# State-space layer, mixture of experts and chained attention over eight batches

A Trainium2 kernel in raw Bass, and a series of changes to it. Each change is traced through the code, then its result is given.

The kernel writes one instruction queue per engine: SP moves data by DMA, and the tensor, scalar, vector and Pool engines compute. Phase a projects and convolves each batch, a single `tensor_tensor_scan` runs the state recurrence for all batches, phase b adds the expert mixture, phase c runs attention units in a ring of four, and phase f normalises and stores the result. In phases a, b and f a `staged` loop lets an engine work on several batches at once. Large scratch arrays `big` and `at` are reused by several phases, and matmul results pass through the PSUM tensors `bank_x`, `bank_s`, `bank_o` and `bank_m`. All order between engines comes from semaphore counts; the `now` and `before` waits expect one initial credit, which Pool adds in its `credit` loop.

## The inputs

The reference program's inputs, by name, type and shape:

~~~text
L0_attn_x: float32 [8, 512, 128]
L0_attn_ln_gamma: float32 [128]
L0_attn_ln_beta: float32 [128]
L0_attn_W_in: float32 [128, 512]
L0_attn_conv_w: float32 [256, 1, 4]
L0_attn_conv_b: float32 [256]
L0_attn_A_log: float32 [16]
L0_attn_B_mat: float32 [16, 256]
L0_attn_C_mat: float32 [256, 16]
L0_attn_D_vec: float32 [256]
L0_attn_Wd: float32 [256, 256]
L0_attn_bd: float32 [256]
L0_attn_W_out: float32 [256, 128]
L0_ffn_router_w: float32 [128, 8]
L0_ffn_router_b: float32 [8]
L0_ffn_expert_w: float32 [8, 128, 128]
L0_ffn_expert_b: float32 [8, 128]
L1_attn_w_Q: float32 [128, 128]
L1_attn_w_K: float32 [128, 128]
L1_attn_w_V: float32 [128, 128]
L1_ffn_ew: float32 [6, 3]
L1_ffn_act_w: float32 [6]
L1_ffn_We: float32 [20, 128, 128]
L1_ffn_be: float32 [20, 128]
L1_ffn_Wq: float32 [6, 128, 128]
L1_ffn_Wk: float32 [6, 128, 128]
L1_ffn_Wv: float32 [6, 128, 128]
L1_ffn_Wo: float32 [6, 128, 128]
L1_ffn_ln_g: float32 [128]
L1_ffn_ln_b: float32 [128]
~~~

## The kernel

This version passes the check below. Parts that the changes do not touch are left out, as marked.

~~~python
from contextlib import ExitStack
import concourse.bass as bass
from concourse import mybir
F32 = mybir.dt.float32
BF16 = mybir.dt.bfloat16
ACT = mybir.ActivationFunctionType
ALU = mybir.AluOpType
AX = mybir.AxisListType
P = 128
NB = 8
L = 512
D = 128
NT = L // P
DI = 256
NH = DI // P
NS = 16
KC = 4
NE = 8
NODES = 6
HU = 8
GH = 4
COL = 32
RING = 4
EPS_LN = 1e-5
EPS_NODE = 1e-6
TERMS_16 = [(0, 0), (0, 1), (0, 2), (1, 0), (1, 1), (2, 0)]
TERMS_8 = [(a, b) for a in range(3) for b in range(3)]
ROWS_TOP = 128
PK = ["WeQ", "WqP", "WeKT", "WkP", "WeVT", "Wv", "Wo"]
PKC = len(PK) * P + 3 + 4
WA = 3 * P + 2
WN = WA + 2 * P + 1
def need(e, sem, value):
    if isinstance(value, int) and value <= 0:
        return
    e.wait_ge(sem, value)
def build(nc, a):
    f = lambda name, shape: nc.dram_tensor(name, shape, F32).ap()
    w_d = f("w_d", (NODES, P, WN))
    dB_d = f("dB_d", (NB, NS, 2, L))
    hs_d = f("hs_d", (NB, NS, L))
    x2T_d, x2_d, x3_d = f("x2T_d", (NB, P, L)), f("x2_d", (NB, P, NT * D)), f("x3_d", (NB, P, NT * D))
    nodes_d = f("nodes_d", ((NODES + 1) * NB, P, L))
    with ExitStack() as ctx:
        def sb(name, shape, dt=F32):
            return ctx.enter_context(nc.sbuf_tensor(name, shape, dt))
        def sem(name):
            return ctx.enter_context(nc.semaphore(name))
        bank_x = ctx.enter_context(nc.psum_tensor("bank_x", [P, 2, 1024], F32))
        bank_s = ctx.enter_context(nc.psum_tensor("bank_s", [P, 2, 512], F32))
        bank_o = ctx.enter_context(nc.psum_tensor("bank_o", [P, 512], F32))
        bank_m = ctx.enter_context(nc.psum_tensor("bank_m", [P, 512], F32))
# ... lines 53 to 67 left out
        mean_w = sb("mean_w", [P, NS])
        rw = sb("rw", [P, NE])
        rb = sb("rb", [P, NE])
        rank = sb("rank", [P, NE])
        xw = sb("xw", [P, NE * D])
        xb = sb("xb", [NE, D])
        wc = sb("wc", [P, 3, P])
        lngb = sb("lngb", [P, 2, D])
        big = sb("big", [P, 30 * 1024])
        xs_all = big[:, 0:8192]
        sg_all = big[:, 8192:16384]
        qst = big[:, 0:8192].bitcast(BF16).rearrange("p (u h n) -> p u h n", u=RING, h=HU)
        kst = big[:, 8192:16384].bitcast(BF16).rearrange("p (u h n) -> p u h n", u=RING, h=HU)
        PT = big[:, 16384:24576].rearrange("p (k h c n) -> p k h c n", k=2, h=GH, c=2)
        wk = big[:, 16384:30720]
        at = sb("at", [P, 15 * 1024])
        o = [0]
        def cut(n):
            o[0] += n
            return at[:, o[0] - n:o[0]]
        st_qk = [cut(WA + 2 * L) for _ in range(2)]
        st_v = [cut(P + L) for _ in range(2)]
        st_o = [cut(P + 2)[:, 0:P + 1] for _ in range(2)]
        q_sb = [cut(L) for _ in range(RING)]
        qf, kf = cut(L), cut(L)
        qp = cut(3 * L // 2).bitcast(BF16).rearrange("p (t n) -> p t n", t=3)
        kp_ = cut(3 * L // 2).bitcast(BF16).rearrange("p (t n) -> p t n", t=3)
        ot_sb = cut(L)
        assert o[0] <= 15 * 1024, o
        atb = big[:, 24576:30720]
        o2 = [0]
        def cut2(n):
            o2[0] += n
            return atb[:, o2[0] - n:o2[0]]
        vaug = [cut2(NT * HU * COL).rearrange("p (c h m) -> p c h m", c=NT, h=HU) for _ in range(2)]
        ctx_sb = cut2(L)
        ctxT = cut2(L)
        no_sb = cut2(L)
        x2s = cut2(L)
        x3s = cut2(L)
        nm = cut2(32).rearrange("p (g n) -> p g n", g=2)
        mr = cut2(16)
        mp = cut2(24).bitcast(BF16)
        mT = cut2(64).bitcast(BF16)
        rec = cut2(16).rearrange("p (t h) -> p t h", t=NT)
        stt = cut2(NT * 6).rearrange("p (t s) -> p t s", t=NT)
        mv = cut2(NT * 2).rearrange("p (t s) -> p t s", t=NT)
        rs = cut2(NT)
        rs0 = cut2(NT)
# ... lines 117 to 164 left out
        S = {}
        credit = []
        def now(e, name, b, n=1, k=None):
            e.wait_ge(S[name], n * b + (n if k is None else k) + 1)
        def before(e, name, b, n=1):
            e.wait_ge(S[name], n * b + 1)
# ... lines 171 to 190 left out
        UC, U = 2 * NB, 2 * NB + NODES * NB
        QC, QU = UC // RING, U // RING
# ... lines 193 to 200 left out
        def at_(c, q, r):
            x = Kind()
            x.q, x.r = q + r // RING, r % RING
            x.u = RING * x.q + x.r
            if isinstance(q, int):
                if not 0 <= x.u < U:
                    return None
                c = kc if x.u < UC else kn
            x.c, x.un = c, x.u - UC
            x.b = 2 * x.q + x.r // 2
            x.half = x.r % 2
            x.turn = x.q - QC * c.node
            return x
# ... lines 214 to 243 left out
        def led_group(c, q, r, k):
            return (at_(c, q, r), 1) if k == 0 else (at_(c, q, r + 1), 0)
        def staged(e, body, depth):
            for b in range(depth - 1):
                body(b)
            with e.Fori(depth - 1, NB) as it:
                body(it)
            for b in range(NB, NB + depth - 1):
                body(b)
        def batch(b):
            return not isinstance(b, int) or 0 <= b < NB
        @block.sync
        def _(sp):
# ... lines 257 to 264 left out
            def row(t, i):
                return t[bass.ds(i, 1)].rearrange("o p n -> (o p) n")
            def when(*waits):
                for x, v in waits:
                    need(sp, x, v)
                    if not isinstance(v, int):
                        sp.sem_inc(passed, 1)
            def tokens(t, i):
                return t[bass.ds(i, 1)].rearrange("o (t p) d -> p (o t) d", p=P)
            def body(b):
                if batch(b):
                    when((S["a_hn"], b + 1))
                    sp.dma_start(xt, tokens(a["x"], b)).then_inc(S["a_x"], 16)
                if isinstance(b, int) and b == 0:
                    weights(first_weights, s_w)
                if isinstance(b, int) and b == 1:
                    weights(other_weights, s_w2)
                    sp.dma_start(pk_sb, a["pk"].rearrange("c p n -> p c n")).then_inc(S["p_in"], 16)
                b = b - 3
                if batch(b):
                    when((S["a_mb_ev"], b + 2))
                    for t, first in ((0, COL), (1, 0)):
                        sp.dma_start(dB_d[bass.ds(b, 1)][:, :, t, :].rearrange("o n l -> (o n) l"),
                                     dbx[first:first + NS, :]).then_inc(S["a_dB_out"], 16)
            staged(sp, body, 4)
            sp.wait_ge(S["a_dB_out"], 32 * NB + 1)
            sp.dma_start(db, dB_d.rearrange("b n t l -> (b n) t l")).then_inc(S["r_in"], 16)
            sp.wait_ge(S["r_hs"], 1)
            sp.dma_start(hs_d.rearrange("b n l -> (b n) l"), hs).then_inc(S["r_out"], 16)
            sp.wait_ge(S["r_out"], 16)
            def body(b):
                if batch(b):
                    when((S["b_mv"], b + 1), (S["b_c_ps"], 2 * b + 1))
                    sp.dma_start(xt, tokens(a["x"], b)).then_inc(S["b_x"], 16)
                    sp.dma_start(hsb, row(hs_d, b)).then_inc(S["b_hs"], 16)
                if isinstance(b, int) and b == 0:
                    sp.wait_ge(S["p_ev"], 2)
                    sp.dma_start(w_d.rearrange("c p n -> p c n"), po_sb).then_inc(S["p_out"], 16)
                b = b - 2
                if batch(b):
                    when((S["b_x2"], b + 2))
                    sp.dma_start(row(x2_d, b), x2w).then_inc(S["b_out"], 16)
                    when((S["b_x2T_ev"], b + 2))
                    sp.dma_start(row(x2T_d, b), x2Tw).then_inc(S["b_outT"], 16)
            staged(sp, body, 3)
            sp.wait_ge(S["b_out"], 16 * NB + 1)
            sp.wait_ge(S["b_outT"], 16 * NB + 1)
            sp.wait_ge(S["p_out"], 16)
            sp.wait_ge(S["c_ones"], 3)
            def load_qk(x):
                if x is None:
# ... lines 316 to 318 left out
                if x.c.node:
                    when((S["c_store"], 16 * (x.un + 1)))
                    sp.dma_start(t[:, 0:WA], row(w_d, x.un // NB)[:, 0:WA]).then_inc(done, 16)
                    sp.dma_start(t[:, WA:WA + L], row(nodes_d, x.un)).then_inc(done, 16)
                    sp.dma_start(t[:, WA + L:WA + 2 * L], row(nodes_d, (x.un // 40) * NB + x.un % NB)).then_inc(done, 16)
                else:
                    sp.dma_start(t[:, WA:WA + L], row(x2T_d, x.u // 2)).then_inc(done, 16)
            def load_v(x):
                if x is None:
# ... lines 328 to 330 left out
                if x.c.node:
                    when((S["c_store"], 16 * (x.un + 1)))
                    sp.dma_start(t[:, 0:P], row(w_d, x.un // NB)[:, WA:WA + P]).then_inc(done, 16)
                    sp.dma_start(t[:, P:P + L], row(nodes_d, ((x.un // NB + 1) // 2) * NB + x.un % NB)).then_inc(done, 16)
                else:
                    sp.dma_start(t[:, P:P + L], row(x2T_d, x.u // 2)).then_inc(done, 16)
            def load_o(x):
# ... lines 338 to 340 left out
                when((S["c_wo_ev"], x.un - 1))
                sp.dma_start(st_o[x.half], row(w_d, x.un // NB)[:, WA + P:WN]).then_inc(S[f"c_o{x.half}"], 16)
            def stack(x):
                if x is None:
# ... lines 345 to 382 left out
            def body(c, q, r):
                load_qk(at_(c, q, r + 4))
                load_v(at_(c, q, r + 2))
                load_x2(at_(c, q, r))
                store(at_(c, q, r - 1))
                load_o(at_(c, q, r + 1))
                stack(at_(c, q, r + 3))
                store_x3(at_(c, q, r - 1))
            units(sp, body)
            store(at_(kn, QU - 1, RING - 1))
            sp.wait_ge(S["c_store"], 16 * (NB + NODES * NB))
            sp.wait_ge(S["c_x3out"], 16 * NB)
            def body(b):
                if batch(b):
                    when((S["f_tT_ps"], b + 1))
                    sp.dma_start(no_sb, row(nodes_d, b + NODES * NB)).then_inc(S["f_n_in"], 16)
                b = b - 1
                if batch(b):
                    when((S["f_z"], b + 1))
                    sp.dma_start(x2s, row(x3_d, b)).then_inc(S["f_x3_in"], 16)
                b = b - 1
                if batch(b):
                    when((S["f_y"], b + 2))
                    sp.dma_start(tokens(a["out"], b), x3s.rearrange("p (t d) -> p t d", t=NT)).then_inc(S["f_out"], 16)
# ... lines 407 to 409 left out
        def _(pool):
            for x in credit:
                pool.sem_inc(x, 1)
            pool.memset(ident[:, :], 0.0).then_inc(s_id, 1)
            pool.memset(identb[:, :], 0.0).then_inc(s_id, 1)
            pool.memset(half[:, :], -0.5).then_inc(s_c, 1)
            pool.memset(eps_ln[:, :], EPS_LN).then_inc(s_c, 1)
            pool.memset(eps_node[:, :], EPS_NODE).then_inc(s_c, 1)
            pool.memset(mean_w[:, :], 1.0 / DI).then_inc(s_c, 1)
            pool.memset(cbuf[:, :, 0:KC], 0.0).then_inc(s_c, 1)
            for e_ in range(NE):
                pool.memset(rank[:, e_:e_ + 1], float(NE - e_)).then_inc(s_c, 1)
            pool.wait_ge(s_id, 2)
            for m in (ident, identb):
                pool.affine_select(out=m[:, :], in_=m[:, :], compare_op=ALU.not_equal, fill=1.0, base=0,
                                   pattern=[[-1, P]], channel_multiplier=1).then_inc(s_id, 1)
            pool.wait_ge(s_c, 5 + NE)
            def rstd(mv_, t0, t1, eps, ready, link, done):
                pool.wait_ge(*ready)
                pool.tensor_tensor(t0, mv_[:, :, 1], eps, ALU.add).then_inc(link[0], 1)
                pool.wait_ge(*link)
                pool.tensor_tensor(t1, t0, half[:, :], ALU.pow).then_inc(done, 1)
            with pool.Fori(0, NB) as b:
                rstd(mva, rsa0, rsa, eps_ln[:, :], (S["a_mv"], b + 2), (S["a_rs_link"], b + 2), S["a_rs"])
            def body(b):
                if batch(b):
                    rstd(mva, rsa0, rsa, eps_ln[:, :], (S["b_mv"], b + 2), (S["b_rs_link"], b + 2), S["b_rs"])
                b = b - 1
                if batch(b):
                    rstd(mvb, rsb0, rsb, eps_ln[:, :], (S["b_mv2"], b + 2), (S["b_rs2_link"], b + 2), S["b_rs2"])
            staged(pool, body, 2)
            pool.wait_ge(S["b_x2T_ev"], NB + 1)
            pool.wait_ge(S["b_out"], 16 * NB + 1)
            pool.wait_ge(S["b_outT"], 16 * NB + 1)
            pool.memset(kst[64:P, :, :, :], 1.0).then_inc(S["c_ones"], 1)
            for j in range(2):
                pool.wait_ge(S["c_ones"], j + 1)
                pool.memset(vaug[j], 1.0).then_inc(S["c_ones"], 1)
            pool.wait_ge(S["c_ones"], 3)
            def in_parts(src, dst, base, done, n):
                pool.tensor_copy(dst[:, 0, :], src).then_inc(S["c_pool"], 1)
# ... lines 451 to 479 left out
            def body(c, q, r):
                residual_rstd(at_(c, q, r - 1))
                split(at_(c, q, r + 3))
            units(pool, body)
            def body(b):
                if batch(b - 1):
                    rstd(mv2, rs20, rs2, eps_ln[:, :], (S["f_mv2"], b + 1), (S["f_rs2_link"], b + 1), S["f_rs2"])
                if batch(b):
                    rstd(mv, rs0, rs, eps_node[:, :], (S["f_mv"], b + 2), (S["f_rs_link"], b + 2), S["f_rs"])
            staged(pool, body, 2)
        @block.scalar
        def _(act):
# ... lines 492 to 495 left out
            def body(b):
                b0, b1, b2 = b, b - 1, b - 2
                if batch(b2):
                    now(act, "a_z_ev", b2, NH)
                    before(act, "a_sp", b2)
                    act.activation(ab, rl, ACT.Abs).then_inc(S["a_ab"], 1)
                    now(act, "a_ab", b2, 2, 1)
                    act.activation(ab, ab, ACT.Exp, scale=-1.0).then_inc(S["a_ab"], 1)
                    now(act, "a_ab", b2, 2)
                    act.activation(ab, ab, ACT.Ln, bias=1.0).then_inc(S["a_ln"], 1)
                if batch(b0):
                    now(act, "a_hT_ps", b0)
                    before(act, "a_win_ps", b0)
                    act.activation(hT, bank_m[:, :], ACT.Identity, bias=gb[:, 1:2], scale=gb[:, 0:1]).then_inc(S["a_hT_ev"], 1)
                if batch(b1):
                    now(act, "a_yh", b1)
                    now(act, "a_g_ev", b1)
                    act.activation(tg, yh, ACT.Tanh).then_inc(S["a_th"], 1)
                if batch(b0):
                    now(act, "a_win_ps", b0)
                    before(act, "a_yh", b0)
                    act.activation(cbuf[:, :, KC:KC + L], bx0.rearrange("p (h n) -> p h n", h=NH), ACT.Copy).then_inc(S["a_xs_ev"], 1)
                    before(act, "a_xs", b0)
                    act.activation(tg, bx1.rearrange("p (h n) -> p h n", h=NH), ACT.Tanh, scale=0.5).then_inc(S["a_tg"], 1)
                if batch(b2):
                    now(act, "a_mb_ps", b2)
                    before(act, "a_dB_out", b2, 32)
                    act.activation(dbx[0:NS, :], bank_o[0:NS, :], ACT.Copy)
                    act.activation(dbx[COL:COL + NS, :], bank_o[COL:COL + NS, :], ACT.Copy).then_inc(S["a_mb_ev"], 1)
            staged(act, body, 3)
            act.wait_ge(S["r_in"], 16)
            act.wait_ge(S["r_A"], 2)
            act.activation(hn, db[:, 0, :], ACT.Exp, scale=aneg[:, 1:2]).then_inc(S["r_dA"], 1)
            def scale(b, t):
                now(act, "b_e_ps", b, NT, t + 1)
                need(act, S["b_red"], NT * b + t)
                for e_ in range(NE):
                    i = act.activation(scaled[t % 2][:, e_, :], bank_x[:, t % 2, e_ * D:(e_ + 1) * D], ACT.Identity, scale=lgm[:, t, e_:e_ + 1])
                i.then_inc(S["b_sc"], 1)
            def body(b):
                b1, b2 = b - 1, b - 2
                if batch(b1):
                    now(act, "b_xT_ps", b1)
                    before(act, "b_e_ps", b1, NT)
                    act.activation(hT, bank_m[:, :], ACT.Copy).then_inc(S["b_xT_ev"], 1)
                    now(act, "b_lg", b1)
                    before(act, "b_mg", b1)
                    for t in range(NT):
                        act.activation(lge[:, t, :], lg[:, t, :], ACT.Exp, bias=nmx[:, t:t + 1],
                                       accum_out=sm[:, t:t + 1]).then_inc(S["b_ex"], 1)
                    now(act, "b_mg", b1)
                    scale(b1, 0)
                    now(act, "b_mgT_ps", b1)
                    before(act, "b_yb_ps", b1)
                    act.activation(mgT, bank_m[0:NE, :], ACT.Copy).then_inc(S["b_mgT_ev"], 1)
                    for t in range(1, NT):
                        scale(b1, t)
                if batch(b2):
                    now(act, "b_x2T_ps", b2)
                    before(act, "b_outT", b2, 16)
                    act.activation(x2Tw, bank_m[:, :], ACT.Copy).then_inc(S["b_x2T_ev"], 1)
            staged(act, body, 3)
            def ev_qT(x):
# ... lines 559 to 564 left out
            def ev_kh(x):
# ... lines 566 to 568 left out
                if x.c.node:
                    need(act, S["c_sp"], 2 * x.u - 1)
                    act.activation(kf, bank_m[:, :], ACT.Identity, bias=st_qk[x.half][:, 3 * P + 1:WA]).then_inc(S["c_kf_ev"], 1)
                else:
                    need(act, S["c_sp"], 2 * x.u)
# ... lines 574 to 581 left out
            def ev_v(x):
# ... lines 583 to 586 left out
                act.activation(vaug[x.half][:, :, :, 0:x.c.hd],
                               bank_m[:, 0:NT * x.c.np_].rearrange("p (k h m) -> p k h m", k=NT, h=HU), ACT.Copy).then_inc(S["c_v_ev"], 1)
            def ev_m(x, k):
                if x is None:
                    return
                G = 2 * x.u + k
# ... lines 593 to 597 left out
            def ev_pv(x, k):
                if x is None:
                    return
                G = 2 * x.u + k
                need(act, S["c_pv_ps"], 2 * G + 2)
                need(act, S["c_ot_ps"], G)
                act.activation(ot_sb, bank_o[:, :], ACT.Copy).then_inc(S["c_pv_ev"], 1)
            def ev_cT(x):
                x = only(x, True)
# ... lines 607 to 618 left out
            def exp(x, k, i):
                G = 2 * x.u + k
# ... lines 621 to 631 left out
            def body(c, q, r):
                x, last, ahead = at_(c, q, r), at_(c, q, r - 1), at_(c, q, r + 3)
                for k in range(2):
                    for i in range(8):
                        exp(x, k, i)
                        if i == paced(x, 1, 3):
                            ev_pv(*((last, 1) if k == 0 else (x, 0)))
                        if i == paced(x, 5, 4):
                            ev_m(*led_group(c, q, r, k))
                        if k == 0:
                            if i == paced(x, 2, 7):
                                ev_v(at_(c, q, r + 1))
                            if i == 6:
                                ev_cT(last)
                        else:
                            if i == 2:
                                ev_qT(ahead)
                                ev_kh(only(ahead, False))
                            if i == 6:
                                ev_kh(only(ahead, True))
                            if i == 7:
                                ev_qh(ahead)
                                ev_x3T(last)
# ... lines 655 to 663 left out
        def _(pe):
# ... lines 665 to 667 left out
            def body(b):
                b0, b1, b2 = b, b - 1, b - 2
                if batch(b0):
                    now(pe, "a_hn", b0)
                    before(pe, "a_hT_ev", b0)
                    for t in range(NT):
                        mm = pe.transpose(bank_m[:, t * P:(t + 1) * P], hn[:, t * P:(t + 1) * P], ident[:, :])
                    mm.then_inc(S["a_hT_ps"], 1)
                    now(pe, "a_hT_ev", b0)
                    before(pe, "a_xs_ev", b0)
                    before(pe, "a_g_ev", b0)
                    for j in range(2 * NH):
                        mm = pe.matmul(sec(bank_x[:, j // NH, :], j % NH), w_in[:, j * P:(j + 1) * P], hT, start=True, stop=True)
                    mm.then_inc(S["a_win_ps"], 1)
                if batch(b2):
                    now(pe, "a_sp", b2)
                    before(pe, "a_mb_ev", b2)
                    for k in range(NH):
                        pe.matmul(bank_o[COL:COL + NS, :], mean_w[:, :], rl[:, k, :], start=(k == 0), stop=(k == NH - 1))
                        mm = pe.matmul(bank_o[0:NS, :], bmt[:, k, :], xs_at(b2, k), start=(k == 0), stop=(k == NH - 1))
                    mm.then_inc(S["a_mb_ps"], 1)
                if batch(b1):
                    now(pe, "a_xs", b1)
                    before(pe, "a_z_ev", b1, NH)
                    for h in range(NH):
                        for k in range(NH):
                            mm = pe.matmul(bank_s[:, h, :], wd[:, k, h * P:(h + 1) * P], xs_at(b1, k),
                                           start=(k == 0), stop=(k == NH - 1))
                    mm.then_inc(S["a_z_ps"], 1)
            staged(pe, body, 3)
            pe.wait_ge(S["p_in"], 16)
            pe.wait_ge(s_w2, 16 * N_W2)
            pe.wait_ge(S["a_g_ev"], NB + 1)
            pe.wait_ge(S["a_z_ev"], NH * NB + 1)
            for c in range(NODES):
                pe.matmul(bx0[:, c * P:(c + 1) * P], wv(c, "WeKT"), wv(c, "WkP"), start=True, stop=True)
                pe.matmul(bx1[:, c * P:(c + 1) * P], wv(c, "WeVT"), wv(c, "Wv"), start=True, stop=True)
                pe.matmul(bank_s[:, 0, c:c + 1], wv(c, "WkP"), vec(c, 1), start=True, stop=True)
                mm = pe.matmul(bank_s[:, 0, NODES + c:NODES + c + 1], wv(c, "Wv"), vec(c, 2), start=True, stop=True)
            mm.then_inc(S["p_mm"], 1)
            pe.wait_ge(S["p_ev"], 1)
            pe.wait_ge(S["a_mb_ev"], NB + 1)
            for c in range(NODES):
                mm = pe.matmul(bank_o[:, c:c + 1], po_sb[:, c, WA + P:WA + 2 * P], bv_sb[:, c:c + 1], start=True, stop=True)
            mm.then_inc(S["p_mm"], 1)
            def experts(b, t):
                need(pe, S["b_sc"], NT * b + t)
                for j in range(2):
                    mm = pe.matmul(sec(bank_x[:, t % 2, :], j), hT[:, t * P:(t + 1) * P], xw[:, j * 512:(j + 1) * 512],
                                   start=True, stop=True)
                mm.then_inc(S["b_e_ps"], 1)
            def states(b, h):
                pe.matmul(bank_s[:, h, :], cmt[:, h * P:(h + 1) * P], hsb, start=True, stop=True).then_inc(S["b_c_ps"], 1)
            def body(b):
                b0, b1, b2 = b, b - 1, b - 2
                if batch(b1):
                    now(pe, "b_x1", b1)
                    need(pe, S["b_x2T_ev"], b1)
                    for t in range(NT):
                        mm = pe.transpose(bank_m[:, t * P:(t + 1) * P], hn[:, t * P:(t + 1) * P], ident[:, :])
                    mm.then_inc(S["b_xT_ps"], 1)
                if batch(b0):
                    now(pe, "b_hs", b0, 16)
                    before(pe, "b_y", b0)
                    need(pe, S["b_acc"], b0)
                    states(b0, 0)
                if batch(b1):
                    now(pe, "b_xT_ev", b1)
                    for t in range(NT):
                        mm = pe.matmul(bank_m[:, t * NE:(t + 1) * NE], hT[:, t * P:(t + 1) * P], rw[:, :], start=True, stop=True)
                    mm.then_inc(S["b_lg_ps"], 1)
                if batch(b0):
                    states(b0, 1)
                if batch(b1):
                    experts(b1, 0)
                    experts(b1, 1)
                if batch(b0):
                    now(pe, "b_y", b0)
                    before(pe, "b_mv", b0)
                    for t in range(NT):
                        for k in range(NH):
                            mm = pe.matmul(bank_o[:, t * P:(t + 1) * P], yh[:, k, t * P:(t + 1) * P], woh[:, k, :],
                                           start=(k == 0), stop=(k == NH - 1))
                    mm.then_inc(S["b_yo_ps"], 1)
                if batch(b1):
                    now(pe, "b_mg", b1)
                    for t in range(NT):
                        mm = pe.transpose(bank_m[0:NE, t * P:(t + 1) * P], lgm[:, t, :], ident[:, :])
                    mm.then_inc(S["b_mgT_ps"], 1)
                    experts(b1, 2)
                    now(pe, "b_mgT_ev", b1)
                    for t in range(NT):
                        mm = pe.matmul(bank_s[:, 0, t * P:(t + 1) * P], mgT[:, t * P:(t + 1) * P], xb[:, :], start=True, stop=True)
                    mm.then_inc(S["b_yb_ps"], 1)
                    experts(b1, 3)
                if batch(b2):
                    now(pe, "b_x2", b2)
                    before(pe, "b_x2T_ev", b2)
                    for t in range(NT):
                        mm = pe.transpose(bank_m[:, t * P:(t + 1) * P], x2w[:, t * P:(t + 1) * P], ident[:, :])
                    mm.then_inc(S["b_x2T_ps"], 1)
            staged(pe, body, 3)
            reader = [None]
            def misc(sem_, value):
                if reader[0] is not None:
                    need(pe, *reader[0])
                reader[0] = (sem_, value)
            def proj_q(x):
# ... lines 776 to 780 left out
                misc(S["c_q_ev"], x.un + 1)
                pe.matmul(bank_m[:, :], t[:, 0:P], t[:, WA:WA + L], start=True, stop=True).then_inc(S["c_qT_ps"], 1)
            def proj_kh(x):
                if x is None:
                    return
                t = st_qk[x.half]
                need(pe, S[f"c_qk{x.half}"], loaded(x, kn.loads_qk))
                misc(S["c_kf_ev"], x.u + 1)
                w, src = (t[:, 2 * P:3 * P], t[:, WA + L:WA + 2 * L]) if x.c.node else (wc[:, x.half, :], t[:, WA:WA + L])
                pe.matmul(bank_m[:, :], w, src, start=True, stop=True).then_inc(S["c_kh_ps"], 1)
# ... lines 791 to 807 left out
            def scores(x, k, n):
                if x is None:
                    return
                N = 16 * (2 * x.u + k) + n
# ... lines 812 to 817 left out
            def maxima(x, k):
                if x is None:
                    return
                G = 2 * x.u + k
# ... lines 822 to 824 left out
            def scoresT(x, k, i):
                G = 2 * x.u + k
# ... lines 827 to 835 left out
            def output(x, k, kp, step, steps):
                if x is None or not 0 <= step < steps:
                    return
                G = 2 * x.u + k
# ... lines 840 to 851 left out
            def turn(x, k):
                if x is None:
                    return
                G = 2 * x.u + k
# ... lines 856 to 869 left out
            def out_proj(x):
# ... lines 871 to 874 left out
                need(pe, S["c_cT_ev"], x.un + 1)
                misc(S["c_wo_ev"], x.un + 1)
                pe.matmul(bank_m[:, :], st_o[x.half][:, 0:P], ctxT, start=True, stop=True).then_inc(S["c_wo_ps"], 1)
            def turn_x3(x):
                x = only(x, False)
                if x is None or not x.half:
                    return
                need(pe, S["c_x3"], x.b + 1)
                misc(S["c_x3T_ev"], x.b + 1)
                for t in range(NT):
                    mm = pe.transpose(bank_m[:, t * P:(t + 1) * P], x3s[:, t * P:(t + 1) * P], ident[:, :])
                mm.then_inc(S["c_x3T_ps"], 1)
            pe.wait_ge(S["c_ones"], 3)
            pe.wait_ge(S["b_x2T_ev"], NB + 1)
            proj_kh(at_(kc, 0, 0))
            value(at_(kc, 0, 0))
            proj_kh(at_(kc, 0, 1))
            for n in range(16):
                scores(at_(kc, 0, 0), 0, n)
            maxima(at_(kc, 0, 0), 0)
            for n in range(12):
                scores(at_(kc, 0, 0), 1, n)
            proj_kh(at_(kc, 0, 2))
            def ring_reader(c, q):
                return (S["c_qf_ev"], RING * q + 3 - UC) if c.node else (S["c_ot_ev"], 2 * RING * q - 1)
            def body(c, q, r):
                x, last, ahead = at_(c, q, r), at_(c, q, r - 1), at_(c, q, r + 3)
# ... lines 902 to 939 left out
            turn(end, 1)
            turn_ctx(end)
            out_proj(end)
            with pe.Fori(0, NB) as b:
                now(pe, "f_n_in", b, 16)
                before(pe, "f_tT_ev", b)
                for t in range(NT):
                    mm = pe.transpose(bank_m[:, t * P:(t + 1) * P], no_sb[:, t * P:(t + 1) * P], ident[:, :])
                mm.then_inc(S["f_tT_ps"], 1)
        @block.vector
        def _(dve):
            dve.wait_ge(s_w, 16 * N_W)
            dve.wait_ge(s_c, 5 + NE)
            dve.tensor_scalar(cvh[:, :, :], cv[:, :, 0:KC + 1], 0.5, None, ALU.mult).then_inc(s_c, 1)
            dve.tensor_scalar(woh[:, :, :], w_out[:, :, :], 0.5, None, ALU.mult).then_inc(s_c, 1)
            def stats(src, st_, mv_, link, base, done):
                for t in range(NT):
                    dve.bn_stats(st_[:, t, :], src[:, t * D:(t + 1) * D]).then_inc(link, 1)
                need(dve, link, base + NT)
                dve.sem_inc(passed, 1)
                for t in range(NT):
                    i = dve.bn_aggr(mv_[:, t, :], st_[:, t, :])
                i.then_inc(done, 1)
            def normalise(dst, src, mv_, rs_, done):
                for t in range(NT):
# ... lines 965 to 980 left out
            flat = lambda t: t.rearrange("p h n -> p (h n)")
            dve.wait_ge(s_c, 5 + NE + 2)
            def body(b):
                b0, b1, b2 = b, b - 1, b - 2
# ... lines 985 to 999 left out
                if batch(b2):
                    now(dve, "a_ln", b2)
                    dve.scalar_tensor_tensor(rl, rl, 0.0, ab, ALU.max, ALU.add).then_inc(S["a_sp"], 1)
                if batch(b1):
                    now(dve, "a_th", b1)
                    now(dve, "a_yh", b1)
                    dve.scalar_tensor_tensor(halves(xs_all, b1), flat(tg), 1.0, flat(yh), ALU.add, ALU.mult).then_inc(S["a_xs"], 1)
                if batch(b0):
                    now(dve, "a_tg", b0)
                    dve.scalar_tensor_tensor(halves(sg_all, b0), flat(tg), 1.0, bx1, ALU.add, ALU.mult).then_inc(S["a_g_ev"], 1)
                if batch(b1):
                    now(dve, "a_z_ps", b1)
                    before(dve, "a_mb_ps", b1)
                    for h in range(NH):
                        dve.tensor_scalar(rl[:, h, :], bank_s[:, h, :], cv[:, h, KC + 2:KC + 3], None, ALU.add).then_inc(S["a_z_ev"], 1)
            def taps(v, js):
                for j in js:
                    for h in range(NH):
                        if j == 0:
                            i = dve.tensor_scalar(yh[:, h, :], cbuf[:, h, KC:KC + L], cvh[:, h, KC - 1:KC], cvh[:, h, KC:KC + 1],
                                                  ALU.mult, ALU.add)
                        else:
                            v.wait(1)
                            i = dve.scalar_tensor_tensor(yh[:, h, :], cbuf[:, h, KC - j:KC - j + L],
                                                         cvh[:, h, KC - 1 - j:KC - j], yh[:, h, :], ALU.mult, ALU.add)
                        if (j, h) == (KC - 1, NH - 1):
                            i.then_inc(S["a_yh"], 1)
                        else:
                            v.count(i)
            staged(dve, body, 3)
            dve.wait_ge(S["r_in"], 16)
            dve.tensor_tensor(hT, db[:, 1, :], db[:, 0, :], ALU.mult).then_inc(S["r_bx"], 1)
            dve.wait_ge(S["r_dA"], 1)
            dve.wait_ge(S["r_bx"], 1)
            dve.tensor_tensor_scan(hs, hn, hT, 0.0, ALU.mult, ALU.add).then_inc(S["r_hs"], 1)
            dve.wait_ge(S["p_mm"], 1)
            dve.wait_ge(s_w2, 16 * N_W2)
            for c in range(NODES):
                po = po_sb[:, c, :]
                dve.tensor_scalar(po[:, 0:P], wv(c, "WeQ"), vec(c, 3), None, ALU.mult)
                dve.tensor_copy(po[:, P:2 * P], wv(c, "WqP"))
                dve.tensor_scalar(po[:, 2 * P:3 * P], bx0[:, c * P:(c + 1) * P], vec(c, 4), None, ALU.mult)
                dve.tensor_scalar(po[:, 3 * P:3 * P + 1], vec(c, 0), vec(c, 3), None, ALU.mult)
                dve.tensor_scalar(po[:, 3 * P + 1:WA], bank_s[:, 0, c:c + 1], vec(c, 4), None, ALU.mult)
                dve.tensor_scalar(po[:, WA:WA + P], bx1[:, c * P:(c + 1) * P], vec(c, 5), None, ALU.mult)
                dve.tensor_scalar(bv_sb[:, c:c + 1], bank_s[:, 0, NODES + c:NODES + c + 1], vec(c, 5), None, ALU.mult)
                i = dve.tensor_scalar(po[:, WA + P:WA + 2 * P], wv(c, "Wo"), vec(c, 6), None, ALU.mult)
            i.then_inc(S["p_ev"], 1)
            dve.wait_ge(S["p_mm"], 2)
            dve.tensor_copy(po_sb[:, :, WN - 1], bank_o[:, 0:NODES]).then_inc(S["p_ev"], 1)
            def body(b):
                b0, b1, b2 = b, b - 1, b - 2
                A, B = Links("b_link", 2 + 1 + NT, b0), Links("b_link2", 7 + 1 + NT, b1)
                if batch(b1):
                    now(dve, "b_lg_ps", b1)
                    B.count(dve.tensor_tensor(lg, bank_m[:, 0:NT * NE].rearrange("p (t e) -> p t e", t=NT),
                                              rb[:, :].unsqueeze(1).broadcast_to([P, NT, NE]), ALU.add))
                    B.wait()
                    B.count(dve.tensor_reduce(mx, lg, AX.X, ALU.max))
                    B.wait()
                    dve.tensor_scalar(nmx, mx, -1.0, None, ALU.mult).then_inc(S["b_lg"], 1)
                    before(dve, "b_mgT_ps", b1)
                    before(dve, "b_sc", b1, NT)
# ... lines 1063 to 1071 left out
                if batch(b0):
                    A.wait()
                    dve.tensor_tensor(flat(yh), flat(yh), halves(sg_all, b0), ALU.mult).then_inc(S["b_y"], 1)
                if batch(b1):
                    B.wait()
# ... lines 1077 to 1081 left out
                    B.wait()
                    dve.tensor_tensor(lgm, lgm, mx.unsqueeze(2).broadcast_to([P, NT, NE]), ALU.mult).then_inc(S["b_mg"], 1)
                if batch(b2):
                    now(dve, "b_rs2", b2)
# ... lines 1086 to 1095 left out
                if batch(b1):
# ... lines 1097 to 1099 left out
                    before(dve, "b_x2", b1)
                    dve.tensor_tensor(tg[:, 1, :], bank_s[:, 0, :], hn, ALU.add).then_inc(S["b_acc"], 1)
                if batch(b0):
                    now(dve, "b_rs", b0)
# ... lines 1104 to 1114 left out
            def expert_sum(b, t):
                now(dve, "b_sc", b, NT, t + 1)
                dve.tensor_reduce(esum[:, t * D:(t + 1) * D], scaled[t % 2].rearrange("p e d -> p d e"), AX.X, ALU.add).then_inc(S["b_red"], 1)
            staged(dve, body, 3)
            def reduce(x, k, n):
                if x is None:
                    return
                need(dve, S["c_s_ps"], 16 * (2 * x.u + k) + n + 1)
                dve.tensor_reduce(nm[:, k, n:n + 1], bank_s[:, n % 2, :], AX.X, ALU.max, negate=True).then_inc(S["c_red"], 1)
            def parts(x, k, step):
                if x is None:
                    return
                G = 2 * x.u + k
# ... lines 1128 to 1140 left out
            def divide(x, k, step):
                if x is None:
                    return
                G = 2 * x.u + k
# ... lines 1145 to 1154 left out
                dve.tensor_tensor(dst.rearrange("p t (h m) -> p t h m", h=GH), o4[:, :, :, 0:x.c.hd],
                                  rec.unsqueeze(3).broadcast_to([P, NT, GH, x.c.hd]), ALU.mult).then_inc(S["c_ot_ev"], 1)
            def node_out(x):
                x = only(x, True)
# ... lines 1159 to 1161 left out
                need(dve, S["c_store"], 16 * (NB + x.un))
                dve.scalar_tensor_tensor(no_sb, bank_m[:, :], st_o[x.half][:, P:P + 1], q_sb[x.r], ALU.add, ALU.add).then_inc(S["c_wo_ev"], 1)
            def residual(x, step):
                x = only(x, False)
                if x is None or not x.half:
                    return
                if step == 0:
                    need(dve, S["c_x2in"], 16 * x.b + 16)
                    need(dve, S["c_ot_ev"], 4 * x.b + 4)
                    dve.tensor_tensor(ctx_sb, ctx_sb, x2s, ALU.add).then_inc(S["c_xlink"], 1)
                if step == 1:
                    need(dve, S["c_xlink"], (NT + 1) * x.b + 1)
                    stats(ctx_sb, stt, mv, S["c_xlink"], (NT + 1) * x.b + 1, S["c_mv"])
                if step == 2:
# ... lines 1176 to 1178 left out
                    normalise(x3s, ctx_sb, mv, rs, S["c_x3"])
            dve.wait_ge(S["c_ones"], 3)
            for n in range(16):
                reduce(at_(kc, 0, 0), 0, n)
# ... lines 1183 to 1186 left out
            def body(c, q, r):
                x, last = at_(c, q, r), at_(c, q, r - 1)
                for k in range(2):
                    for i in range(8):
                        for j, group in enumerate(led(c, q, r, k, i)):
                            if i == paced(x, 4, 6):
                                divide(*((last, 1) if k == 0 else (x, 0)), j)
                            reduce(*group)
                            if i in (2, 3):
                                parts(*led_group(c, q, r, k), 2 * (i - 2) + j)
                        if (k, i) == (0, paced(x, 5, 7)):
                            residual(last, 0)
                        if (k, i) == (1, 0):
                            residual(last, 1)
                            node_out(last)
                        if (k, i) == (1, 3):
                            residual(last, 2)
# ... lines 1204 to 1210 left out
            def body(b):
                b0, b1, b2 = b, b - 1, b - 2
                if batch(b2):
                    now(dve, "f_rs2", b2)
                    before(dve, "f_out", b2, 16)
                    normalise(x3s, ctx_sb, mv2, rs2, S["f_y"])
                if batch(b1):
                    v = Links("f_link", 2 + NT, b1)
                    now(dve, "f_rs", b1)
                    before(dve, "f_y", b1)
                    normalise(ctx_sb, ctxT, mv, rs, S["f_nm"])
                    now(dve, "f_nm", b1)
                    v.count(dve.tensor_tensor(c3, c3, g0, ALU.mult))
                    v.wait()
                    v.count(dve.tensor_tensor(c3, c3, b0_, ALU.add))
                    v.wait()
                    now(dve, "f_x3_in", b1, 16)
                    dve.tensor_tensor(ctx_sb, ctx_sb, x2s, ALU.add).then_inc(S["f_z"], 1)
                    now(dve, "f_z", b1)
                    stats(ctx_sb, stt2, mv2, v.sem, v.base(), S["f_mv2"])
                if batch(b0):
                    now(dve, "f_tT_ev", b0)
                    stats(ctxT, stt, mv, S["f_link2"], NT * b0 + 1, S["f_mv"])
            staged(dve, body, 3)
def kernel(**inputs):
# ... lines 1236 to 1259 left out
    arrays = {
        "x": i["L0_attn_x"], "cv": cv, "gb": np.stack([i["L0_attn_ln_gamma"], i["L0_attn_ln_beta"]], 1),
        "alog": np.tile(i["L0_attn_A_log"], NB)[:, None], "w_in": i["L0_attn_W_in"], "wd": blocks(i["L0_attn_Wd"]),
# ... lines 1263 to 1270 left out
    a = {k: nc.dram_tensor("in_" + k, v.shape, F32, kind="ExternalInput").ap() for k, v in arrays.items()}
    a["out"] = nc.dram_tensor("out_x", (NB, L, D), F32, kind="ExternalOutput").ap()
# ... lines 1273 to 1276 left out
~~~

## The check

Each version is built for the chip and then run in the instruction-level simulator with its race detector on. The run must end, and the outputs must be finite and agree with the reference within bounds. A version can fail by a data race (a PSUM bank conflict among them), a semaphore race, a deadlock, NaN or inf, wrong values, a read of memory that it has not written, or a refusal by the build. The simulator fills memory that was never written with NaN and refuses most reads of bytes that still belong to an earlier tile.

## Change 1, to the kernel above

This one passes the check and is taken as given; a later change starts from it.

~~~diff
--- before.py
+++ after.py
@@ -25,7 +25,7 @@
 EPS_NODE = 1e-6
 TERMS_16 = [(0, 0), (0, 1), (0, 2), (1, 0), (1, 1), (2, 0)]
 TERMS_8 = [(a, b) for a in range(3) for b in range(3)]
-ROWS_TOP = 128
+TWO_ONES = 1.00193786621093750
 PK = ["WeQ", "WqP", "WeKT", "WkP", "WeVT", "Wv", "Wo"]
 PKC = len(PK) * P + 3 + 4
 WA = 3 * P + 2
~~~

## Change 2, to the kernel above

~~~diff
--- before.py
+++ after.py
@@ -289,6 +289,8 @@
             staged(sp, body, 4)
             sp.wait_ge(S["a_dB_out"], 32 * NB + 1)
             sp.dma_start(db, dB_d.rearrange("b n t l -> (b n) t l")).then_inc(S["r_in"], 16)
+            sp.wait_ge(S["p_ev"], 2)
+            sp.dma_start(w_d.rearrange("c p n -> p c n"), po_sb).then_inc(S["p_out"], 16)
             sp.wait_ge(S["r_hs"], 1)
             sp.dma_start(hs_d.rearrange("b n l -> (b n) l"), hs).then_inc(S["r_out"], 16)
             sp.wait_ge(S["r_out"], 16)
@@ -297,9 +299,6 @@
                     when((S["b_mv"], b + 1), (S["b_c_ps"], 2 * b + 1))
                     sp.dma_start(xt, tokens(a["x"], b)).then_inc(S["b_x"], 16)
                     sp.dma_start(hsb, row(hs_d, b)).then_inc(S["b_hs"], 16)
-                if isinstance(b, int) and b == 0:
-                    sp.wait_ge(S["p_ev"], 2)
-                    sp.dma_start(w_d.rearrange("c p n -> p c n"), po_sb).then_inc(S["p_out"], 16)
                 b = b - 2
                 if batch(b):
                     when((S["b_x2"], b + 2))
@@ -419,11 +418,13 @@
             pool.memset(cbuf[:, :, 0:KC], 0.0).then_inc(s_c, 1)
             for e_ in range(NE):
                 pool.memset(rank[:, e_:e_ + 1], float(NE - e_)).then_inc(s_c, 1)
+            for j in range(2):
+                pool.memset(vaug[j], 1.0).then_inc(s_c, 1)
             pool.wait_ge(s_id, 2)
             for m in (ident, identb):
                 pool.affine_select(out=m[:, :], in_=m[:, :], compare_op=ALU.not_equal, fill=1.0, base=0,
                                    pattern=[[-1, P]], channel_multiplier=1).then_inc(s_id, 1)
-            pool.wait_ge(s_c, 5 + NE)
+            pool.wait_ge(s_c, 7 + NE)
             def rstd(mv_, t0, t1, eps, ready, link, done):
                 pool.wait_ge(*ready)
                 pool.tensor_tensor(t0, mv_[:, :, 1], eps, ALU.add).then_inc(link[0], 1)
@@ -706,9 +707,8 @@
                 mm = pe.matmul(bank_s[:, 0, NODES + c:NODES + c + 1], wv(c, "Wv"), vec(c, 2), start=True, stop=True)
             mm.then_inc(S["p_mm"], 1)
             pe.wait_ge(S["p_ev"], 1)
-            pe.wait_ge(S["a_mb_ev"], NB + 1)
             for c in range(NODES):
-                mm = pe.matmul(bank_o[:, c:c + 1], po_sb[:, c, WA + P:WA + 2 * P], bv_sb[:, c:c + 1], start=True, stop=True)
+                mm = pe.matmul(bank_s[:, 1, c:c + 1], po_sb[:, c, WA + P:WA + 2 * P], bv_sb[:, c:c + 1], start=True, stop=True)
             mm.then_inc(S["p_mm"], 1)
             def experts(b, t):
                 need(pe, S["b_sc"], NT * b + t)
@@ -1027,11 +1027,6 @@
                         else:
                             v.count(i)
             staged(dve, body, 3)
-            dve.wait_ge(S["r_in"], 16)
-            dve.tensor_tensor(hT, db[:, 1, :], db[:, 0, :], ALU.mult).then_inc(S["r_bx"], 1)
-            dve.wait_ge(S["r_dA"], 1)
-            dve.wait_ge(S["r_bx"], 1)
-            dve.tensor_tensor_scan(hs, hn, hT, 0.0, ALU.mult, ALU.add).then_inc(S["r_hs"], 1)
             dve.wait_ge(S["p_mm"], 1)
             dve.wait_ge(s_w2, 16 * N_W2)
             for c in range(NODES):
@@ -1045,8 +1040,13 @@
                 dve.tensor_scalar(bv_sb[:, c:c + 1], bank_s[:, 0, NODES + c:NODES + c + 1], vec(c, 5), None, ALU.mult)
                 i = dve.tensor_scalar(po[:, WA + P:WA + 2 * P], wv(c, "Wo"), vec(c, 6), None, ALU.mult)
             i.then_inc(S["p_ev"], 1)
+            dve.wait_ge(S["r_in"], 16)
+            dve.tensor_tensor(hT, db[:, 1, :], db[:, 0, :], ALU.mult).then_inc(S["r_bx"], 1)
             dve.wait_ge(S["p_mm"], 2)
-            dve.tensor_copy(po_sb[:, :, WN - 1], bank_o[:, 0:NODES]).then_inc(S["p_ev"], 1)
+            dve.tensor_copy(po_sb[:, :, WN - 1], bank_s[:, 1, 0:NODES]).then_inc(S["p_ev"], 1)
+            dve.wait_ge(S["r_dA"], 1)
+            dve.wait_ge(S["r_bx"], 1)
+            dve.tensor_tensor_scan(hs, hn, hT, 0.0, ALU.mult, ALU.add).then_inc(S["r_hs"], 1)
             def body(b):
                 b0, b1, b2 = b, b - 1, b - 2
                 A, B = Links("b_link", 2 + 1 + NT, b0), Links("b_link2", 7 + 1 + NT, b1)
~~~

The change stores `po_sb` earlier, moves the bias matmuls from `bank_o` to `bank_s[:, 1]`, reorders the vector engine's work around the scan, and adds early `vaug` memsets counted on `s_c`. Two things are to be checked: whether the vector engine's wait for `5 + NE + 2` on `s_c` implies that `cvh` and `woh` are written, and whether the early `vaug` memsets are ordered against every other use of those bytes of `big`.

Pool now adds 5 + 8 + 2 = 15 to `s_c`, and the vector engine adds 2 more with the scalings that write `cvh` and `woh`. The vector engine's `dve.wait_ge(s_c, 5 + NE + 2)` asks for 15, which Pool's increments reach alone, so it no longer proves that `cvh` and `woh` are written. The Trainium skill's page "VectorE: DVE Perf Modes" says that the drain between two instructions does not make a read after a write on this engine safe.

The `vaug` memsets write columns 24576 to 26623 of `big`, inside `wk`, and are covered by `pool.wait_ge(s_c, 7 + NE)`, also 15. The vector engine's first wait asks for 13, so both scalings can finish while the `vaug` memsets still run: 13 + 2 = 15. Pool's wait can thus be met by its own fifteen increments or by thirteen of them and the vector engine's two, and it does not order the memsets.

Pool's wait is likely met first: it follows only Pool's own setup, while the vector engine's stands behind `dve.wait_ge(s_w, 16 * N_W)`. This is a semaphore race.

Verdict: it fails with a semaphore race.

Result: the version failed with a semaphore race.

~~~text
SemaphoreRace: Pool (I-1529) waits for semaphore $102 constants_ready >= 15, which can be met by Pool (I-1505) (incremented it to 1), Pool (I-1506) (incremented it to 2), Pool (I-1507) (incremented it to 3), Pool (I-1508) (incremented it to 4), Pool (I-1509) (incremented it to 5), Pool (I-1510) (incremented it to 6), Pool (I-1511) (incremented it to 7), Pool (I-1512) (incremented it to 8), Pool (I-1513) (incremented it to 9), Pool (I-1514) (incremented it to 10), Pool (I-1515) (incremented it to 11), Pool (I-1516) (incremented it to 12), Pool (I-1517) (incremented it to 13), Pool (I-1518) (incremented it to 14), Pool (I-1519) (incremented it to 15) and also by Pool (I-1505) (incremented it to 1), Pool (I-1506) (incremented it to 2), Pool (I-1507) (incremented it to 3), Pool (I-1508) (incremented it to 4), Pool (I-1509) (incremented it to 5), Pool (I-1510) (incremented it to 6), Pool (I-1511) (incremented it to 7), Pool (I-1512) (incremented it to 8), Pool (I-1513) (incremented it to 9), Pool (I-1514) (incremented it to 10), Pool (I-1515) (incremented it to 11), Pool (I-1516) (incremented it to 12), Pool (I-1517) (incremented it to 13), DVE (I-11104) (incremented it to 16), DVE (I-11105) (incremented it to 17): on hardware the wait may pass after either.
~~~

## Change 3, on top of change 1

~~~diff
--- before.py
+++ after.py
@@ -78,6 +78,7 @@
         sg_all = big[:, 8192:16384]
         qst = big[:, 0:8192].bitcast(BF16).rearrange("p (u h n) -> p u h n", u=RING, h=HU)
         kst = big[:, 8192:16384].bitcast(BF16).rearrange("p (u h n) -> p u h n", u=RING, h=HU)
+        kst_f = big[:, 8192:16384].rearrange("p (u n) -> p u n", u=RING)
         PT = big[:, 16384:24576].rearrange("p (k h c n) -> p k h c n", k=2, h=GH, c=2)
         wk = big[:, 16384:30720]
         at = sb("at", [P, 15 * 1024])
@@ -289,6 +290,8 @@
             staged(sp, body, 4)
             sp.wait_ge(S["a_dB_out"], 32 * NB + 1)
             sp.dma_start(db, dB_d.rearrange("b n t l -> (b n) t l")).then_inc(S["r_in"], 16)
+            sp.wait_ge(S["p_ev"], 2)
+            sp.dma_start(w_d.rearrange("c p n -> p c n"), po_sb).then_inc(S["p_out"], 16)
             sp.wait_ge(S["r_hs"], 1)
             sp.dma_start(hs_d.rearrange("b n l -> (b n) l"), hs).then_inc(S["r_out"], 16)
             sp.wait_ge(S["r_out"], 16)
@@ -297,9 +300,6 @@
                     when((S["b_mv"], b + 1), (S["b_c_ps"], 2 * b + 1))
                     sp.dma_start(xt, tokens(a["x"], b)).then_inc(S["b_x"], 16)
                     sp.dma_start(hsb, row(hs_d, b)).then_inc(S["b_hs"], 16)
-                if isinstance(b, int) and b == 0:
-                    sp.wait_ge(S["p_ev"], 2)
-                    sp.dma_start(w_d.rearrange("c p n -> p c n"), po_sb).then_inc(S["p_out"], 16)
                 b = b - 2
                 if batch(b):
                     when((S["b_x2"], b + 2))
@@ -706,9 +706,8 @@
                 mm = pe.matmul(bank_s[:, 0, NODES + c:NODES + c + 1], wv(c, "Wv"), vec(c, 2), start=True, stop=True)
             mm.then_inc(S["p_mm"], 1)
             pe.wait_ge(S["p_ev"], 1)
-            pe.wait_ge(S["a_mb_ev"], NB + 1)
             for c in range(NODES):
-                mm = pe.matmul(bank_o[:, c:c + 1], po_sb[:, c, WA + P:WA + 2 * P], bv_sb[:, c:c + 1], start=True, stop=True)
+                mm = pe.matmul(bank_s[:, 1, c:c + 1], po_sb[:, c, WA + P:WA + 2 * P], bv_sb[:, c:c + 1], start=True, stop=True)
             mm.then_inc(S["p_mm"], 1)
             def experts(b, t):
                 need(pe, S["b_sc"], NT * b + t)
@@ -1027,11 +1026,6 @@
                         else:
                             v.count(i)
             staged(dve, body, 3)
-            dve.wait_ge(S["r_in"], 16)
-            dve.tensor_tensor(hT, db[:, 1, :], db[:, 0, :], ALU.mult).then_inc(S["r_bx"], 1)
-            dve.wait_ge(S["r_dA"], 1)
-            dve.wait_ge(S["r_bx"], 1)
-            dve.tensor_tensor_scan(hs, hn, hT, 0.0, ALU.mult, ALU.add).then_inc(S["r_hs"], 1)
             dve.wait_ge(S["p_mm"], 1)
             dve.wait_ge(s_w2, 16 * N_W2)
             for c in range(NODES):
@@ -1045,8 +1039,13 @@
                 dve.tensor_scalar(bv_sb[:, c:c + 1], bank_s[:, 0, NODES + c:NODES + c + 1], vec(c, 5), None, ALU.mult)
                 i = dve.tensor_scalar(po[:, WA + P:WA + 2 * P], wv(c, "Wo"), vec(c, 6), None, ALU.mult)
             i.then_inc(S["p_ev"], 1)
+            dve.wait_ge(S["r_in"], 16)
+            dve.tensor_tensor(hT, db[:, 1, :], db[:, 0, :], ALU.mult).then_inc(S["r_bx"], 1)
             dve.wait_ge(S["p_mm"], 2)
-            dve.tensor_copy(po_sb[:, :, WN - 1], bank_o[:, 0:NODES]).then_inc(S["p_ev"], 1)
+            dve.tensor_copy(po_sb[:, :, WN - 1], bank_s[:, 1, 0:NODES]).then_inc(S["p_ev"], 1)
+            dve.wait_ge(S["r_dA"], 1)
+            dve.wait_ge(S["r_bx"], 1)
+            dve.tensor_tensor_scan(hs, hn, hT, 0.0, ALU.mult, ALU.add).then_inc(S["r_hs"], 1)
             def body(b):
                 b0, b1, b2 = b, b - 1, b - 2
                 A, B = Links("b_link", 2 + 1 + NT, b0), Links("b_link2", 7 + 1 + NT, b1)
~~~

The change adds the view `kst_f`, stores `po_sb` to `w_d` earlier, moves the bias matmuls from `bank_o` to `bank_s[:, 1]` without the `a_mb_ev` wait, and places the scan after the `po_sb` work. Two things are to be checked: whether all accesses to `bank_s[:, 1]` and `bank_o` stay ordered across engines, and whether the reordered waits on `p_ev`, `p_mm`, `r_in` and `r_hs` form no cycle.

Each half of `bank_s` is 512 fp32, one 2 KiB bank by the Trainium skill's page "PSUM — Partial Sum Buffer". Before the new matmuls, `pe.wait_ge(S["a_z_ev"], NH * NB + 1)` asks for 17, the credit plus 2 × 8 phase-a reads. The copy from `bank_s[:, 1, 0:NODES]` waits for `p_mm` 2 and raises `p_ev` to 2. SP waits for that before it loads `hsb`, and `states` writes `bank_s` only behind `b_hs` 17.

In `bank_o` the scalar engine's last phase-a read raises `a_mb_ev` to 9. SP waits for 9 before its last `dB_d` stores, also ahead of `hsb`. The next writes to `bank_o` stand behind `states` on the tensor queue, so both banks are ordered.

SP issues the `db` load, which raises `r_in`, before it waits for `p_ev` 2. The vector engine then has `r_in`, gets `p_mm` 2 after giving `p_ev` 1, copies, and scans once the scalar engine's `r_dA` arrives. SP takes `p_ev` 2, then `r_hs`. None of these waits needs a transfer that SP issues after its wait for `p_ev`, so no cycle forms.

Verdict: it passes the check.

Result: the version passed the check.

## Change 4, to the kernel above

~~~diff
--- before.py
+++ after.py
@@ -78,6 +78,7 @@
         sg_all = big[:, 8192:16384]
         qst = big[:, 0:8192].bitcast(BF16).rearrange("p (u h n) -> p u h n", u=RING, h=HU)
         kst = big[:, 8192:16384].bitcast(BF16).rearrange("p (u h n) -> p u h n", u=RING, h=HU)
+        kst_f = big[:, 8192:16384].rearrange("p (u n) -> p u n", u=RING)
         PT = big[:, 16384:24576].rearrange("p (k h c n) -> p k h c n", k=2, h=GH, c=2)
         wk = big[:, 16384:30720]
         at = sb("at", [P, 15 * 1024])
@@ -99,7 +100,8 @@
         def cut2(n):
             o2[0] += n
             return atb[:, o2[0] - n:o2[0]]
-        vaug = [cut2(NT * HU * COL).rearrange("p (c h m) -> p c h m", c=NT, h=HU) for _ in range(2)]
+        vaug = [at[:, o_ * 1024:(o_ + 1) * 1024].rearrange("p (c h m) -> p c h m", c=NT, h=HU) for o_ in (10, 11)]
+        assert NT * HU * COL == 1024 and max(o[0], NODES * (PKC + WN + 1)) <= 10 * 1024
         ctx_sb = cut2(L)
         ctxT = cut2(L)
         no_sb = cut2(L)
~~~

The change adds the view `kst_f`, moves both `vaug` buffers from `atb` to columns 10240 to 12287 of `at` with an assertion, and so shifts the later `cut2` buffers down. Two things are to be checked: whether those columns of `at` hold no other live data while `vaug` is in use, and whether the shifted buffers, from `ctx_sb` on, are written only after earlier users of their bytes in `wk` finish.

The printed `cut` calls take 2820 columns for `st_qk`, 1280 for `st_v`, 260 for `st_o`, 2048 for `q_sb`, 1024 for `qf` and `kf`, 1536 for the two part buffers and 512 for `ot_sb`: 9480. The weight preparation needs `NODES * (PKC + WN + 1)` = 6 × 1547 = 9282. The new assertion holds both at or below 10240, where `vaug[0]` starts; `vaug[1]` ends at 12288, inside the 15360 columns of `at`. Neither set reaches `vaug`.

The buffers from `ctx_sb` to `rs0` take 2752 columns and now start at 24576, above `PT`, which ends there, and run to 27328. Before its `c_ones` memsets Pool waits for `b_x2T_ev` 9, `b_out` 129 and `b_outT` 129, the last evacuation and stores of phase b. `c_ones` then reaches 3 by one `kst` and two `vaug` memsets, and SP, the tensor engine and the vector engine each wait for 3 before phase c. That gate already preceded the reuse of these bytes, by `vaug` up to 26624 and by `ctx_sb` and its neighbours beyond. The same gate precedes Pool's first write of `vaug` in its new columns. The order holds.

Verdict: it passes the check.

Result: the version passed the check.
